# Q/K projection matmuls: contraction over each image's own 64 partitions, and both images projected in the same pipeline step

A Trainium2 kernel in raw Bass, reviewed for correctness before it was run.

## The reference

~~~python
import numpy as np
import jax
import jax.numpy as jnp
def _softmax(x, axis=-1):
    return jax.nn.softmax(x, axis=axis)
def _gelu(x):
    return jax.nn.gelu(x, approximate=True)
def _silu(x):
    return jax.nn.silu(x)
def _sigmoid(x):
    return jax.nn.sigmoid(x)
def _layernorm(x, axis=-1, eps=1e-05):
    m = jnp.mean(x, axis=axis, keepdims=True)
    v = jnp.var(x, axis=axis, keepdims=True)
    return (x - m) / jnp.sqrt(v + eps)
def _scatter_add(tgt, idx, src, axis=0):
    return tgt.at[idx].add(src)
def _segment_sum(src, seg, n):
    return jax.ops.segment_sum(src, seg, n)
kernel_name = 'mk_conv_seq_d2_conv_nchw256_r4_ece2c6'
def setup_inputs(seed: int=0):
    np.random.seed(seed)
    _w = jnp.asarray
    def _rec_inputs():
        import jax
        import jax.numpy as jnp
        _gk = jax.random.key(seed)
        x = -0.000125 + 0.9999 * jax.random.normal(jax.random.fold_in(_gk, 1), (32, 64, 16, 16), jnp.float32)
        return x
    x = _rec_inputs()
    def _L0_conv_setup():
        import jax, jax.numpy as jnp
        from jax import lax
        import numpy as np
        key = jax.random.key(seed)
        k1, k2, k3 = jax.random.split(key, 3)
        B, C, H, W = (32, 64, 16, 16)
        KC, KS = (5, 5)
        x = jax.random.normal(k1, (B, C, H, W), dtype=jnp.float32)
        w_c = jax.random.normal(k2, (1, 1, KC), dtype=jnp.float32) * 0.3
        w_s = jax.random.normal(k3, (1, 2, KS, KS), dtype=jnp.float32) * 0.2
        return {'x': x, 'w_c': w_c, 'w_s': w_s}
    _L0_conv_all = _L0_conv_setup()
    _L0_conv_in = {k: v for k, v in _L0_conv_all.items() if k in ('w_c', 'w_s')}
    del _L0_conv_all
    def _L1_conv_setup():
        import math
        import jax, jax.numpy as jnp
        import numpy as np
        CHANNELS = 64
        NUM_HEADS = 4
        GROUPS = 32
        EPS = 1e-05
        key = jax.random.key(seed)
        ks = jax.random.split(key, 7)
        b, c, h, w = (8, CHANNELS, 48, 48)
        return {'x': jax.random.normal(ks[0], (b, c, h, w), dtype=jnp.float32), 'gn_w': jax.random.uniform(ks[1], (c,), dtype=jnp.float32), 'gn_b': jax.random.normal(ks[2], (c,), dtype=jnp.float32) * 0.02, 'qkv_w': jax.random.normal(ks[3], (3 * c, c), dtype=jnp.float32) * (1.0 / math.sqrt(c)), 'qkv_b': jax.random.normal(ks[4], (3 * c,), dtype=jnp.float32) * 0.02, 'proj_w': jax.random.normal(ks[5], (c, c), dtype=jnp.float32) * (1.0 / math.sqrt(c)), 'proj_b': jax.random.normal(ks[6], (c,), dtype=jnp.float32) * 0.02}
    _L1_conv_all = _L1_conv_setup()
    _L1_conv_in = {k: v for k, v in _L1_conv_all.items() if k in ('gn_w', 'gn_b', 'qkv_w', 'qkv_b', 'proj_w', 'proj_b')}
    del _L1_conv_all
    return {'x': x, 'L0_conv_w_c': _L0_conv_in['w_c'], 'L0_conv_w_s': _L0_conv_in['w_s'], 'L1_conv_gn_w': _L1_conv_in['gn_w'], 'L1_conv_gn_b': _L1_conv_in['gn_b'], 'L1_conv_qkv_w': _L1_conv_in['qkv_w'], 'L1_conv_qkv_b': _L1_conv_in['qkv_b'], 'L1_conv_proj_w': _L1_conv_in['proj_w'], 'L1_conv_proj_b': _L1_conv_in['proj_b']}
def reference(x, L0_conv_w_c, L0_conv_w_s, L1_conv_gn_w, L1_conv_gn_b, L1_conv_qkv_w, L1_conv_qkv_b, L1_conv_proj_w, L1_conv_proj_b):
    import jax
    import jax.numpy as jnp
    def _L0_conv_ref(x, w_c, w_s):
        import jax, jax.numpy as jnp
        from jax import lax
        import numpy as np
        y = jnp.mean(x, axis=(2, 3))
        y = lax.conv_general_dilated(y[:, None, :], w_c, (1,), 'SAME')[:, 0, :]
        yc = jax.nn.sigmoid(x * y[:, :, None, None])
        avg_out = jnp.mean(yc, axis=1, keepdims=True)
        max_out = jnp.max(yc, axis=1, keepdims=True)
        sa_in = jnp.concatenate([avg_out, max_out], axis=1)
        sa = jax.nn.sigmoid(lax.conv_general_dilated(sa_in, w_s, (1, 1), 'SAME'))
        return yc * sa + x
    def _L1_conv_ref(x, gn_w, gn_b, qkv_w, qkv_b, proj_w, proj_b):
        import math
        import jax, jax.numpy as jnp
        import numpy as np
        CHANNELS = 64
        NUM_HEADS = 4
        GROUPS = 32
        EPS = 1e-05
        b, c, h, w = x.shape
        nh = NUM_HEADS
        hd = c // nh
        hw = h * w
        xg = x.reshape(b, GROUPS, c // GROUPS, h, w)
        mean = jnp.mean(xg, axis=(2, 3, 4), keepdims=True)
        var = jnp.mean(jnp.square(xg - mean), axis=(2, 3, 4), keepdims=True)
        xn = (xg - mean) * jax.lax.rsqrt(var + EPS)
        xn = xn.reshape(b, c, h, w) * gn_w[None, :, None, None] + gn_b[None, :, None, None]
        qkv = jnp.einsum('bchw,oc->bohw', xn, qkv_w) + qkv_b[None, :, None, None]
        q, k, v = jnp.split(qkv, 3, axis=1)
        q = q.reshape(b, nh, hd, hw)
        k = k.reshape(b, nh, hd, hw)
        v = v.reshape(b, nh, hd, hw)
        scale = 1.0 / math.sqrt(hd)
        attn = jnp.einsum('bndi,bndj->bnij', q, k) * scale
        attn = jax.nn.softmax(attn, axis=-1)
        out = jnp.einsum('bnij,bndj->bndi', attn, v)
        out = out.reshape(b, c, h, w)
        out = jnp.einsum('bchw,oc->bohw', out, proj_w) + proj_b[None, :, None, None]
        return x + out
    def _gn(v, G=32, eps=1e-05):
        B_, C_, H_, W_ = v.shape
        g = v.reshape(B_, G, C_ // G, H_, W_)
        m = jnp.mean(g, axis=(2, 3, 4), keepdims=True)
        s = jnp.var(g, axis=(2, 3, 4), keepdims=True)
        return ((g - m) / jnp.sqrt(s + eps)).reshape(v.shape)
    def _ln_c(v, eps=1e-06):
        m = jnp.mean(v, axis=1, keepdims=True)
        s = jnp.var(v, axis=1, keepdims=True)
        return (v - m) / jnp.sqrt(s + eps)
    def _ln_t(v, eps=1e-05):
        m = jnp.mean(v, axis=-1, keepdims=True)
        s = jnp.var(v, axis=-1, keepdims=True)
        return (v - m) / jnp.sqrt(s + eps)
    def _to_tokens(v):
        B_, C_, H_, W_ = v.shape
        return v.reshape(B_, C_, H_ * W_).transpose(0, 2, 1)
    def _from_tokens(t, like):
        B_, C_, H_, W_ = like.shape
        return t.transpose(0, 2, 1).reshape(B_, C_, H_, W_)
    x = _L0_conv_ref(x, L0_conv_w_c, L0_conv_w_s)
    x = _L1_conv_ref(x, L1_conv_gn_w, L1_conv_gn_b, L1_conv_qkv_w, L1_conv_qkv_b, L1_conv_proj_w, L1_conv_proj_b)
    return x
_drawn_inputs = setup_inputs
def setup_inputs(seed=0):
    import zlib
    import numpy as np
    out = dict(_drawn_inputs(seed))
    spreads = {}
    factors = {'L0_conv_w_c': 6.445,
     'L0_conv_w_s': 15.909,
     'L1_conv_gn_b': 2.963,
     'L1_conv_qkv_b': 3.23,
     'L1_conv_proj_b': 2.797}
    for name, (base, spread) in spreads.items():
        noise = np.random.default_rng([zlib.crc32(name.encode()), seed]).standard_normal(out[name].shape)
        drawn = base * np.exp(spread * noise) if base else spread * noise
        out[name] = jnp.asarray(drawn.astype(out[name].dtype))
    for name, factor in factors.items():
        out[name] = (out[name] * factor).astype(out[name].dtype)
    return out
~~~

## The kernel before

This version passed the check below.

~~~python
from contextlib import ExitStack
import concourse.bass as bass
from concourse import mybir
F32 = mybir.dt.float32
BF16 = mybir.dt.bfloat16
ALU = mybir.AluOpType
ACT = mybir.ActivationFunctionType
AX = mybir.AxisListType
P = 128
IMAGES, C, SIDE = 32, 64, 16
N = SIDE * SIDE
PAIRS = IMAGES // 2
HEADS, HD = 4, 16
TILES = N // P
KS = 5
GROUP = 4
GROUPS = PAIRS // GROUP
SLOTS = 6
KQ = SLOTS * HD
UNITS = 2 * HEADS
RING = 4
EARLY = (0, 1, GROUP)
EPS = 1e-5
LEAD = HEADS
SCALE = float(HD) ** -0.5
KPAD = SIDE * (SIDE + KS - 1)
C_DX, C_BAND = 0, KS * SIDE
PADC = C + KS - 1
C_IDENT = C_BAND + 2 * PADC
C_MEAN = C_IDENT + P
C_GROUP = C_MEAN + 2
C_END = C_GROUP + P
TSTRIDE = KPAD + P
def program(nc, x, w_rows, vecs, w_all, select, consts, out):
    ctx = ExitStack()
    with ctx:
        def sb(name, shape, dt=F32):
            return ctx.enter_context(nc.sbuf_tensor(name, shape, dt))
        def sem(name):
            return ctx.enter_context(nc.semaphore(name))
        bank = [ctx.enter_context(nc.psum_tensor(f"bank{i}", [P, 512], F32)) for i in range(8)]
        parts_dram = nc.dram_tensor("parts_dram", [RING, 3, 2, HD, HEADS * 2 * N], BF16).ap()
        gate_dram = nc.dram_tensor("gate_dram", [IMAGES, N], F32).ap()
        xall = sb("xall", [P, PAIRS, N])
        ycall = sb("ycall", [P, PAIRS, N])
        gate = sb("gate", [P, PAIRS, N])
        con = sb("con", [P, C_END])
        wall = sb("wall", [P, 448])
        vec = sb("vec", [P, 5])
        wrow = sb("wrow", [P, KS + 2 * KS * KS])
        ident = con[:, C_IDENT:C_IDENT + P]
        groupavg = con[:, C_GROUP:C_GROUP + P]
        identb = sb("identb", [P, P], BF16)
        ysum = sb("ysum", [P, PAIRS])
        tapprod = sb("tapprod", [P, KS, P])
        band = sb("band", [P, P])
        yscale = sb("yscale", [P, PAIRS])
        bandprod = sb("bandprod", [P, 2 * KS * SIDE * KS])
        bandrow = sb("bandrow", [P, TILES, 2, KS * SIDE])
        toep = sb("toep", [P, 2 * TILES * TSTRIDE])
        junk = sb("junk", [P, 1])
        maps = sb("maps", [P, TILES, 2, IMAGES])
        gate_s = sb("gate_s", [IMAGES, 2, N])
        sel = sb("sel", [2 * GROUP, 2 * P])
        warm = sb("warm", [P, 512], BF16)
        pbias = sb("pbias", [P, 1])
        bn6 = sb("bn6", [P, 6])
        mv = sb("mv", [P, 2])
        gmv = sb("gmv", [P, 2])
        sq = sb("sq", [P, 1])
        negvar = sb("negvar", [P, 1])
        vareps = sb("vareps", [P, 1])
        gna = sb("gna", [P, 1])
        gnb = sb("gnb", [P, 1])
        xn = sb("xn", [P, RING, N])
        z32 = sb("z32", [P, 2 * N])
        rest = sb("rest", [P, 2 * N])
        parts = sb("parts", [P, RING, 3, 2 * N], BF16)
        qs = sb("qs", [P, RING, HEADS, 2, N], BF16)
        ks = sb("ks", [P, RING, HEADS, 2, N], BF16)
        negmax = sb("negmax", [P, RING, HEADS, 2, TILES], BF16)
        maxrow = sb("maxrow", [16, RING, P], BF16)
        pt = sb("pt", [P, UNITS, TILES, N])
        vs = sb("vs", [P, RING, TILES, 2, HEADS, 2 * HD])
        rstd = sb("rstd", [P, 1])
        mhalf = sb("mhalf", [P, 1])
        eps = sb("eps", [P, 1])
        o_tok = sb("otok", [P, 2 * N // 32, 32])
        orec = sb("orec", [P, 2 * N // 32])
        onorm = sb("onorm", [P, 2 * N])
        yo = sb("yo", [P, RING, N])
        b_qk, b_v, b_p, w_gn, b_gn = (vec[:, i:i + 1] for i in range(5))
        w_qk = [wall[:, a * P:(a + 1) * P] for a in range(2)]
        w_v = wall[:, 256:384]
        w_p = wall[:, 384:448]
        yconv_bank, gate_bank = [bank[2], bank[6]], {0: bank[3], 1: bank[4], GROUP: bank[2]}
        s_bank = [bank[0], bank[1]]
        st_bank = [bank[2], bank[3]]
        o_bank = bank[4]
        z_bank = bank[5]
        v_psum = bank[6][:, 0:256]
        mt_psum = bank[6][0:16, 320:384].bitcast(BF16)
        y_psum = bank[7][:, 0:256]
        gs_psum = bank[7][:, 0:2]
        rows_in, con_in, ident_in, wall_in, vec_in, sel_in = sem("rows_in"), sem("con_in"), sem("ident_in"), sem("wall_in"), sem("vec_in"), sem("sel_in")
        x_in = [sem(f"x_in{g}") for g in range(GROUPS)]
        mhalf_ready, eps_ready = sem("mhalf_ready"), sem("eps_ready")
        identb_ready, fixed_ready = sem("identb_ready"), sem("fixed_ready")
        ysum_ready, yconv_ready, ys_ready = sem("ysum_ready"), sem("yconv_ready"), sem("ys_ready")
        yc_ready, yt_ready, maps_done = sem("yc_ready"), sem("yt_ready"), sem("maps_done")
        warm_ready, spread_ready = sem("warm_ready"), sem("spread_ready")
        prod_ready, band_ready, toep_zero, toep_in = sem("prod_ready"), sem("band_ready"), sem("toep_zero"), sem("toep_in")
        tapprod_ready, tap_ready, tables_ready = sem("tapprod_ready"), sem("tap_ready"), sem("tables_ready")
        sconv_ready, gate_ready = sem("sconv_ready"), sem("gate_ready")
        gate_out = [sem("gate_out0"), sem("gate_out1")]
        gate_in = [sem(f"gate_in{g}") for g in range(GROUPS)]
        pb_ready, pbias_ready = sem("pb_ready"), sem("pbias_ready")
        u_ready, x1_ready = sem("u_ready"), sem("x1_ready")
        gn_stat, gn_var, gn_shift = sem("gn_stat"), sem("gn_var"), sem("gn_shift")
        gs_ready, xn_ready = sem("gs_ready"), sem("xn_ready")
        z_ready, v_ready = sem("z_ready"), sem("v_ready")
        p1_ready, z32_ready = sem("p1_ready"), sem("z32_ready")
        split_step = sem("split_step")
        parts_out, stack_in = sem("parts_out"), [sem(f"stack_in{r}") for r in range(RING)]
        s_ready, max_done = sem("s_ready"), sem("max_done")
        mt_ready, mrow_ready, mrow_in = sem("mt_ready"), sem("mrow_ready"), sem("mrow_in")
        st_ready, exp_done = sem("st_ready"), sem("exp_done")
        vs_ready, pv_done = sem("vs_ready"), sem("pv_done")
        norm_step, y_ready = sem("norm_step"), sem("y_ready")
        sq_ready, negvar_ready, vareps_ready, rstd_ready, gn_scale = sem("sq_ready"), sem("negvar_ready"), sem("vareps_ready"), sem("rstd_ready"), sem("gn_scale")
        yo_ready, out_ready = sem("yo_ready"), sem("out_ready")
        stored = sem("stored")
        def wait(eng, semaphore, value):
            if not isinstance(value, int) or value > 0:
                eng.wait_ge(semaphore, value)
        def at(t, p):
            return t[:, p, :] if isinstance(p, int) else t[:, bass.ds(p, 1), :].rearrange("p a n -> p (a n)")
        AHEAD, BEHIND = 5, 2
        LOOP_FROM, LOOP_TO = 2, 10
        def stands_in(aside, k, u):
            if isinstance(k, int) and (k, u) in aside:
                aside[k, u]()
        def pipeline(eng, turn):
            def peeled(turns):
                for k in turns:
                    turn(k, lambda d, k=k: (k + d) % RING, lambda d, k=k: 0 <= k + d < PAIRS,
                         lambda d, k=k: (k + d) // RING + 1)
            peeled(range(-AHEAD, LOOP_FROM))
            with eng.Fori(0, (LOOP_TO - LOOP_FROM) // RING, 1) as laps:
                for j in range(LOOP_FROM, LOOP_FROM + RING):
                    turn(laps * RING + j, lambda d, j=j: (j + d) % RING, lambda d: True,
                         lambda d, j=j: laps + ((j + d) // RING + 1))
            peeled(range(LOOP_TO, PAIRS + BEHIND))
        def gate_write(eng, chunk, first, last):
            eng.wait_ge(gate_ready, chunk + 1)
            eng.dma_start(gate_dram[first:last, :], gate_s[0:last - first, chunk, :]).then_inc(gate_out[chunk], 16)
        def gate_read(eng, g):
            eng.wait_ge(gate_out[min(g, 1)], 16)
            for a in range(2):
                src = gate_dram[2 * g * GROUP:2 * (g + 1) * GROUP, :].rearrange("(q i) n -> i q n", i=2)[a]
                eng.dma_start(gate[C * a:C * (a + 1), g * GROUP:(g + 1) * GROUP, :],
                              src.unsqueeze(0).broadcast_to([C, GROUP, N])).then_inc(gate_in[g], 16)
        block = ctx.enter_context(nc.Block())
        @block.sync
        def _(sp):
            sp.dma_start(wrow[:, :], w_rows.partition_broadcast(P)).then_inc(rows_in, 16)
            sp.dma_start(con[:, 0:C_IDENT], consts[:, 0:C_IDENT]).then_inc(con_in, 16)
            for g in range(GROUPS):
                sp.dma_start(xall[:, g * GROUP:(g + 1) * GROUP, :],
                             x[2 * g * GROUP:2 * (g + 1) * GROUP].rearrange("(g i) c n -> (i c) g n", i=2)).then_inc(x_in[g], 16)
                if g == 0:
                    sp.dma_start(sel[:, :], select).then_inc(sel_in, 16)
                    sp.dma_start(con[:, C_IDENT:C_END], consts[:, C_IDENT:C_END]).then_inc(ident_in, 16)
            sp.wait_ge(toep_zero, 1)
            sp.wait_ge(band_ready, 2)
            for y in range(SIDE // TILES):
                r = slice(SIDE * y, SIDE * (y + 1))
                dst = toep[r, :].rearrange("p (a c) -> p a c", c=TSTRIDE)[:, :, y * SIDE:(y + KS) * SIDE]
                sp.dma_start(dst, bandrow[r, :, :, :].rearrange("p t m n -> p (t m) n")).then_inc(toep_in, 16)
            sp.dma_start(wall[:, :], w_all).then_inc(wall_in, 16)
            sp.dma_start(vec[:, :], vecs).then_inc(vec_in, 16)
            gate_write(sp, 0, 0, 2 * GROUP)
            gate_read(sp, 0)
            aside = {(-1, 1): lambda: gate_read(sp, 2), (0, 1): lambda: gate_read(sp, 3)}
            def turn(k, slot, has, lap):
                stands_in(aside, k, 0)
                if has(0):
                    wait(sp, mrow_ready, k + 1)
                    sp.dma_start(qs[KQ:KQ + 1, slot(0), :, :, :].rearrange("p h a (t n) -> p (h a t) n", t=TILES),
                                 maxrow[:, slot(0), :]).then_inc(mrow_in, 16)
                if has(2):
                    r = slot(2)
                    wait(sp, parts_out, 16 * (k + 3))
                    for first, q_parts, k_part in ((0, 3, 0), (3, 2, 1), (5, 1, 2)):
                        rows = slice(first * HD, (first + q_parts) * HD)
                        src_q = parts_dram[r, 0:q_parts, 0, :, :].rearrange("s d n -> d s n")
                        src_k = parts_dram[r, k_part, 1, :, :].unsqueeze(1).broadcast_to([HD, q_parts, HEADS * 2 * N])
                        sp.dma_start(qs[rows, r, :, :, :].rearrange("p h a n -> p (h a n)"), src_q).then_inc(stack_in[r], 16)
                        sp.dma_start(ks[rows, r, :, :, :].rearrange("p h a n -> p (h a n)"), src_k).then_inc(stack_in[r], 16)
                stands_in(aside, k, 1)
                if has(3):
                    r = slot(3)
                    wait(sp, split_step, 3 * (k + 4))
                    sp.dma_start(parts_dram[r].rearrange("s g d (h n) -> (g d h) s n", h=HEADS), parts[:, r, :, :]).then_inc(parts_out, 16)
                if has(-2):
                    wait(sp, out_ready, k - 1)
                    if isinstance(k, int):
                        dst = out[2 * (k - 2):2 * (k - 1)].rearrange("i c n -> (i c) n")
                    else:
                        dst = out[bass.ds(2 * (k - 2), 2)].rearrange("i c n -> (i c) n")
                    sp.dma_start(dst, at(xall, k - 2)).then_inc(stored, 16)
            pipeline(sp, turn)
            sp.wait_ge(stored, 16 * PAIRS)
        @block.gpsimd
        def _(pool):
            nc.gpsimd.memset(eps[:, :], EPS).then_inc(eps_ready, 1)
            nc.gpsimd.memset(mhalf[:, :], -0.5).then_inc(mhalf_ready, 1)
            nc.gpsimd.memset(warm[:, :], 0.0).then_inc(warm_ready, 1)
            nc.gpsimd.memset(toep[:, :], 0.0).then_inc(toep_zero, 1)
            pool.wait_ge(mhalf_ready, 1)
            pool.wait_ge(eps_ready, 1)
            pool.wait_ge(rows_in, 16)
            pool.wait_ge(con_in, 16)
            for d in range(KS):
                diagonal = con[:, C_BAND:C_IDENT].rearrange("p (i c) -> p i c", i=2)[:, :, d:d + C]
                nc.gpsimd.tensor_tensor(tapprod[:, d, :].rearrange("p (i c) -> p i c", i=2), diagonal,
                                        wrow[:, d:d + 1].unsqueeze(2).broadcast_to([P, 2, C]), ALU.mult).then_inc(tapprod_ready, 1)
            nc.gpsimd.memset(vs[:, :, :, :, :, :].rearrange("p r t a h d -> p (r t a h) d")[:, :, HD:2 * HD], 1.0).then_inc(fixed_ready, 1)
            pool.wait_ge(fixed_ready, 1)
            nc.gpsimd.memset(ks[KQ:KQ + 1, :, :, :, :], 1.0).then_inc(fixed_ready, 1)
            pool.wait_ge(fixed_ready, 2)
            pool.wait_ge(vec_in, 16)
            def turn(k, slot, has, lap):
                if has(5) and not (isinstance(k, int) and k + 5 in EARLY):
                    if isinstance(k, int) and k + 4 in EARLY:
                        pool.wait_ge(x1_ready, k + 5)
                    for g in [(k + 5) // GROUP] if isinstance(k, int) else range(1, GROUPS):
                        pool.wait_ge(gate_in[g], 32)
                    nc.gpsimd.tensor_tensor(at(ycall, k + 5), at(ycall, k + 5), at(gate, k + 5), ALU.mult).then_inc(u_ready, 1)
                    pool.wait_ge(u_ready, k + 6)
                    nc.gpsimd.tensor_tensor(at(xall, k + 5), at(ycall, k + 5), at(xall, k + 5), ALU.add).then_inc(x1_ready, 1)
                if has(4):
                    wait(pool, gn_var, k + 5)
                    nc.gpsimd.tensor_tensor(sq[:, :], gmv[:, 0:1], gmv[:, 0:1], ALU.mult).then_inc(sq_ready, 1)
                    wait(pool, sq_ready, k + 5)
                    nc.gpsimd.tensor_tensor(negvar[:, :], sq[:, :], gmv[:, 1:2], ALU.add).then_inc(negvar_ready, 1)
                    wait(pool, negvar_ready, k + 5)
                    nc.gpsimd.tensor_tensor(vareps[:, :], eps[:, :], negvar[:, :], ALU.subtract).then_inc(vareps_ready, 1)
                    wait(pool, vareps_ready, k + 5)
                    nc.gpsimd.tensor_tensor(rstd[:, :], vareps[:, :], mhalf[:, :], ALU.pow).then_inc(rstd_ready, 1)
                on_pool = has(3) and not (isinstance(k, int) and k + 3 == 0)
                if on_pool:
                    r = slot(3)
                    wait(pool, p1_ready, k + 4)
                    wait(pool, z32_ready, k + 4)
                    wait(pool, split_step, 3 * (k + 3))
                    nc.gpsimd.tensor_tensor(rest[:, :], z32[:, :], parts[:, r, 0, :], ALU.subtract).then_inc(split_step, 1)
                    wait(pool, split_step, 3 * (k + 3) + 1)
                if has(4):
                    wait(pool, rstd_ready, k + 5)
                    wait(pool, xn_ready, k + 4)
                    nc.gpsimd.tensor_tensor(gna[:, :], rstd[:, :], w_gn, ALU.mult).then_inc(gn_scale, 1)
                if on_pool:
                    nc.gpsimd.tensor_scalar(parts[:, r, 1, :], rest[:, :], 1.0, 0.0, ALU.mult, ALU.add).then_inc(split_step, 1)
                    wait(pool, split_step, 3 * (k + 3) + 2)
                    nc.gpsimd.tensor_tensor(parts[:, r, 2, :], rest[:, :], parts[:, r, 1, :], ALU.subtract).then_inc(split_step, 1)
                if has(-2) and not (isinstance(k, int) and k - 2 == PAIRS - 1):
                    wait(pool, yo_ready, k - 1)
                    nc.gpsimd.tensor_tensor(at(xall, k - 2), yo[:, slot(-2), :], at(xall, k - 2), ALU.add).then_inc(out_ready, 1)
            pipeline(pool, turn)
        @block.scalar
        def _(act):
            act.wait_ge(mhalf_ready, 1)
            nc.scalar.activation(junk[:, :], mhalf[:, :], ACT.Sigmoid).then_inc(tables_ready, 1)
            def channel_gate(g):
                act.wait_ge(yconv_ready, g + 1)
                nc.scalar.activation(yscale[:, g * GROUP:(g + 1) * GROUP], yconv_bank[g % 2][:, g * GROUP:(g + 1) * GROUP],
                                     ACT.Copy, scale=1.0 / N).then_inc(ys_ready, 1)
                act.wait_ge(ys_ready, g + 1)
                for p in range(g * GROUP, (g + 1) * GROUP):
                    nc.scalar.activation(ycall[:, p, :], xall[:, p, :], ACT.Sigmoid,
                                         scale=yscale[:, p:p + 1]).then_inc(yc_ready, 1)
            def spatial_gate(chunk, images):
                act.wait_ge(sconv_ready, chunk + 1)
                nc.scalar.activation(gate_s[0:images, chunk, :], bank[4][0:images, 0:N], ACT.Sigmoid).then_inc(gate_ready, 1)
            act.wait_ge(ident_in, 16)
            nc.scalar.copy(identb[:, :], ident).then_inc(identb_ready, 1)
            channel_gate(0)
            channel_gate(1)
            spatial_gate(0, 2 * GROUP)
            channel_gate(2)
            channel_gate(3)
            act.wait_ge(pbias_ready, 1)
            def rest_of_gates():
                spatial_gate(1, IMAGES - 2 * GROUP)
                gate_write(act, 1, 2 * GROUP, IMAGES)
            def exp_table():
                act.wait_ge(tables_ready, 1)
                nc.scalar.activation(junk[:, :], mhalf[:, :], ACT.Exp).then_inc(tables_ready, 1)
            aside = {(-2, 3): rest_of_gates, (-1, 0): lambda: gate_read(act, 1), (-1, 3): exp_table}
            def turn(k, slot, has, lap):
                for u in range(UNITS):
                    stands_in(aside, k, u)
                    if u == 0 and has(0):
                        wait(act, mt_ready, k + 1)
                        nc.scalar.copy(maxrow[:, slot(0), :], mt_psum).then_inc(mrow_ready, 1)
                    if u == 5 and has(4):
                        wait(act, gn_shift, k + 5)
                        nc.scalar.activation(xn[:, slot(4), :], at(xall, k + 4), ACT.Identity, bias=gnb[:, 0:1], scale=gna[:, 0:1]).then_inc(xn_ready, 1)
                    if has(-1 if u < LEAD else 0):
                        wait(act, st_ready, UNITS * k + u - LEAD + 1)
                        if u == 0:
                            wait(act, pv_done, 2 * (k - 1))
                        if u == LEAD:
                            wait(act, pv_done, 2 * k - 1)
                        nc.scalar.activation(pt[:, (u + LEAD) % UNITS, :, :].rearrange("p t n -> p (t n)"), st_bank[u % 2][:, :],
                                             ACT.Exp, scale=SCALE).then_inc(exp_done, 1)
                    if u == 0 and has(3):
                        wait(act, z_ready, k + 4)
                        wait(act, parts_out, 16 * k)
                        nc.scalar.activation(parts[:, slot(3), 0, :], z_bank[:, :], ACT.Identity, bias=b_qk).then_inc(p1_ready, 1)
                    if u == 1 and has(3):
                        wait(act, split_step, 3 * (k + 2) + 1)
                        nc.scalar.activation(z32[:, :], z_bank[:, :], ACT.Identity, bias=b_qk).then_inc(z32_ready, 1)
                    if u == 2 and has(1):
                        wait(act, v_ready, k + 2)
                        nc.scalar.copy(vs[:, slot(1), :, :, :, :].rearrange("p t a h d -> p (t a h) d")[:, :, 0:HD],
                                       v_psum.rearrange("p (g d) -> p g d", d=HD)).then_inc(vs_ready, 1)
                    if u == 4 and has(-2) and not (isinstance(k, int) and k - 2 == PAIRS - 1):
                        wait(act, y_ready, k - 1)
                        if not has(3):
                            wait(act, out_ready, k - 5)
                        nc.scalar.activation(yo[:, slot(-2), :], y_psum, ACT.Identity, bias=pbias[:, 0:1]).then_inc(yo_ready, 1)
            pipeline(act, turn)
        @block.vector
        def _(dve):
            dve.wait_ge(rows_in, 16)
            dve.wait_ge(con_in, 16)
            rows = 2 * KS
            dx_mask = con[:, C_DX:C_DX + SIDE * KS].rearrange("p (x d) -> p x d", d=KS).unsqueeze(1).broadcast_to([P, rows, SIDE, KS])
            dx_w = wrow[:, KS:KS + rows * KS].rearrange("p (r d) -> p r d", d=KS).unsqueeze(2).broadcast_to([P, rows, SIDE, KS])
            nc.vector.tensor_tensor(bandprod[:, :].rearrange("p (r x d) -> p r x d", r=rows, d=KS), dx_mask, dx_w,
                                    ALU.mult).then_inc(prod_ready, 1)
            dve.wait_ge(prod_ready, 1)
            nc.vector.tensor_reduce(bandrow[:, 0, :, :].rearrange("p m n -> p (m n)"),
                                    bandprod[:, :].rearrange("p (n d) -> p n d", d=KS), AX.X, ALU.add).then_inc(band_ready, 1)
            dve.wait_ge(band_ready, 1)
            nc.vector.tensor_copy(bandrow[:, 1, :, :], bandrow[:, 0, :, :]).then_inc(band_ready, 1)
            dve.wait_ge(tapprod_ready, KS)
            nc.vector.tensor_reduce(band[:, :], tapprod[:, :, :].rearrange("p d c -> p c d"), AX.X, ALU.add).then_inc(tap_ready, 1)
            def ysums(g):
                dve.wait_ge(x_in[g], 16)
                nc.vector.tensor_reduce(ysum[:, g * GROUP:(g + 1) * GROUP], xall[:, g * GROUP:(g + 1) * GROUP, :],
                                        AX.X, ALU.add).then_inc(ysum_ready, 1)
            def channel_maps(first, last):
                for p in range(first, last):
                    dve.wait_ge(yt_ready, p + 1)
                    product = bank[p % 4][:, 0:2 * (P + 2)].rearrange("p (t n) -> p t n", t=TILES)
                    nc.vector.tensor_reduce(maps[:, :, 1, 2 * p:2 * p + 2],
                                            product[:, :, 0:P].rearrange("p t (i c) -> p t i c", c=C),
                                            AX.X, ALU.max).then_inc(maps_done, 1)
                    nc.vector.tensor_copy(maps[:, :, 0, 2 * p:2 * p + 2], product[:, :, P:P + 2]).then_inc(maps_done, 1)
            def early_x1(p):
                dve.wait_ge(spread_ready, EARLY.index(p) + 1)
                if p == GROUP:
                    dve.wait_ge(x1_ready, p)
                nc.vector.tensor_tensor(ycall[:, p, :], ycall[:, p, :], gate_bank[p][:, 0:N], ALU.mult).then_inc(u_ready, 1)
                dve.wait_ge(u_ready, p + 1)
                nc.vector.tensor_tensor(xall[:, p, :], ycall[:, p, :], xall[:, p, :], ALU.add).then_inc(x1_ready, 1)
            aside = {(-5, 0): lambda: early_x1(0), (-4, 0): lambda: early_x1(1), (-1, 0): lambda: early_x1(GROUP), (-4, 7): lambda: channel_maps(4, 8),
                     (-3, 2): lambda: channel_maps(8, 10), (-3, 3): lambda: channel_maps(10, 12), (-3, 7): lambda: channel_maps(12, 16)}
            ysums(0)
            ysums(1)
            channel_maps(0, GROUP)
            ysums(2)
            ysums(3)
            dve.wait_ge(pb_ready, 1)
            dve.wait_ge(vec_in, 16)
            nc.vector.tensor_tensor(pbias[:, :], bank[5][:, 0:1], b_p, ALU.add).then_inc(pbias_ready, 1)
            def turn(k, slot, has, lap):
                def last(d):
                    return isinstance(k, int) and k + d == PAIRS - 1
                def gn_stats(i):
                    p = k + 5
                    if i == 0:
                        wait(dve, x1_ready, p + 1)
                        op = nc.vector.bn_stats(bn6[:, :], at(xall, p))
                    elif i == 1:
                        op = nc.vector.bn_aggr(mv[:, :], bn6[:, :])
                    else:
                        wait(dve, gn_stat, 3 * p + 2)
                        op = nc.vector.scalar_tensor_tensor(mv[:, 1:2], mv[:, 0:1], mv[:, 0:1], mv[:, 1:2], ALU.mult, ALU.add)
                    op.then_inc(gn_stat, 1)
                def gn_group(i):
                    p = k + 4
                    if True:
                        wait(dve, gs_ready, p + 1)
                        wait(dve, gn_shift, p)
                        op = nc.vector.tensor_scalar(gmv[:, :], gs_psum, -1.0, None, ALU.mult)
                    op.then_inc(gn_var, 1)
                def gn_shifts():
                    wait(dve, gn_scale, k + 5)
                    nc.vector.scalar_tensor_tensor(gnb[:, :], gmv[:, 0:1], gna[:, 0:1], b_gn, ALU.mult, ALU.add).then_inc(gn_shift, 1)
                def norm(i, d, image=None):
                    steps, sums = 4 * (k + d), 2 * (k + d + 1)
                    cols, blocks = slice(0, 2 * N), slice(0, 2 * N // 32)
                    if image is not None:
                        steps, sums = steps + 4 * image, sums - 1 + image
                        cols, blocks = slice(image * N, (image + 1) * N), slice(image * N // 32, (image + 1) * N // 32)
                    if i == 0:
                        wait(dve, pv_done, sums)
                        if image == 0:
                            dve.wait_ge(norm_step, steps)
                        op = nc.vector.transpose(o_tok[:, blocks, :].rearrange("p b c -> p (b c)"), o_bank[:, cols])
                    else:
                        wait(dve, norm_step, steps + i)
                        if i == 1:
                            op = nc.vector.reciprocal(orec[:, blocks], o_tok[:, blocks, HD])
                        elif i == 2:
                            op = nc.vector.tensor_tensor(o_tok[:, blocks, 0:HD], o_tok[:, blocks, 0:HD],
                                                         orec[:, blocks].unsqueeze(2).broadcast_to([P, blocks.stop - blocks.start, HD]), ALU.mult)
                        else:
                            if image == 0:
                                dve.wait_ge(y_ready, k + d)
                            op = nc.vector.transpose(onorm[:, cols], o_tok[:, blocks, :].rearrange("p b c -> p (b c)"))
                    op.then_inc(norm_step, 1)
                for u in range(UNITS):
                    stands_in(aside, k, u)
                    if has(1):
                        wait(dve, s_ready, UNITS * (k + 1) + u + 1)
                        nc.vector.tensor_reduce(negmax[:, slot(1), u % HEADS, u // HEADS, :],
                                                s_bank[u % 2][:, :].rearrange("p (t n) -> p t n", t=TILES),
                                                AX.X, ALU.max, negate=True).then_inc(max_done, 1)
                    if u == 0 and has(4):
                        gn_group(u)
                    if u <= 2 and has(-2):
                        norm(u + 1, -2, 1 if last(-2) else None)
                    if u == 2 and isinstance(k, int) and k + 3 == 0:
                        dve.wait_ge(p1_ready, 1)
                        dve.wait_ge(z32_ready, 1)
                        nc.vector.tensor_tensor(rest[:, :], z32[:, :], parts[:, 0, 0, :], ALU.subtract).then_inc(split_step, 1)
                        dve.wait_ge(split_step, 1)
                        nc.vector.tensor_copy(parts[:, 0, 1, :], rest[:, :]).then_inc(split_step, 1)
                        dve.wait_ge(split_step, 2)
                        nc.vector.tensor_tensor(parts[:, 0, 2, :], rest[:, :], parts[:, 0, 1, :], ALU.subtract).then_inc(split_step, 1)
                    if u == 3 and has(5):
                        gn_stats(0)
                    if u == 4:
                        if has(5):
                            wait(dve, gn_stat, 3 * (k + 5) + 1)
                        if has(4):
                            gn_shifts()
                        if has(5):
                            gn_stats(1)
                    if u == 5 and has(5):
                        gn_stats(2)
                    if u == 4 and last(-1):
                        for i in range(4):
                            norm(i, -1, 0)
                    if u == 7 and has(-1):
                        norm(0, -1, 1 if last(-1) else None)
                    if u == 4 and last(-2):
                        dve.wait_ge(y_ready, PAIRS)
                        dve.wait_ge(out_ready, PAIRS - 1)
                        nc.vector.scalar_tensor_tensor(xall[:, PAIRS - 1, :], y_psum, pbias[:, 0:1], xall[:, PAIRS - 1, :],
                                                       ALU.add, ALU.add).then_inc(out_ready, 1)
            pipeline(dve, turn)
        @block.tensor
        def _(pe):
            def keep_busy(count, bank=bank[3]):
                for _ in range(count):
                    pe.matmul(bank[:, :], warm[:, 0:P], warm[:, :], start=True, stop=True)
            pe.wait_ge(warm_ready, 1)
            keep_busy(18, bank[5])
            def channel_conv(g):
                pe.wait_ge(ysum_ready, g + 1)
                if g >= 2:
                    pe.wait_ge(ys_ready, g - 1)
                pe.matmul(yconv_bank[g % 2][:, g * GROUP:(g + 1) * GROUP], band[:, :], ysum[:, g * GROUP:(g + 1) * GROUP],
                          start=True, stop=True).then_inc(yconv_ready, 1)
            def transposes(g):
                for p in range(g * GROUP, (g + 1) * GROUP):
                    pe.wait_ge(yc_ready, p + 1)
                    if p >= 4:
                        pe.wait_ge(maps_done, 2 * (p - 3))
                    if p == 6:
                        pe.wait_ge(ys_ready, 3)
                    if p == 7:
                        pe.wait_ge(u_ready, 1)
                    for t in range(TILES):
                        mm = pe.matmul(bank[p % 4][:, t * (P + 2):(t + 1) * (P + 2)], ycall[:, p, t * P:(t + 1) * P],
                                       con[:, C_IDENT:C_GROUP], start=True, stop=True)
                    mm.then_inc(yt_ready, 1)
            def spatial_conv(chunk, first, last):
                pe.wait_ge(maps_done, last)
                for t in range(TILES):
                    for m in range(2):
                        c = (2 * t + m) * TSTRIDE - t * P + KS // 2 * SIDE
                        mm = pe.matmul(bank[4][0:last - first, 0:N], maps[:, t, m, first:last], toep[:, c:c + N],
                                       start=(t == 0 and m == 0), stop=(t == TILES - 1 and m == 1))
                mm.then_inc(sconv_ready, 1)
            def spread_gate(p, chunk):
                pe.wait_ge(gate_ready, chunk + 1)
                pe.wait_ge(sel_in, 16)
                first = p % GROUP * P
                pe.matmul(gate_bank[p][:, 0:N], sel[:, first:first + P], gate_s[0:2 * GROUP, chunk, :],
                          start=True, stop=True).then_inc(spread_ready, 1)
            def transposes_2_3():
                transposes(2)
                transposes(3)
            aside = {(-5, 0): lambda: transposes(1), (-3, 2): transposes_2_3,
                     (-2, 2): lambda: spatial_conv(1, 2 * GROUP, IMAGES), (-2, 3): lambda: keep_busy(4), (-2, 4): lambda: spread_gate(GROUP, 1), (-1, 0): lambda: keep_busy(3),
                     (-4, 0): lambda: keep_busy(8, bank[5])}
            aside.update({(-1, u): lambda: keep_busy(2) for u in range(1, UNITS)})
            aside.update({(0, u): lambda: keep_busy(1, bank[4]) for u in range(UNITS)})
            pe.wait_ge(tap_ready, 1)
            channel_conv(0)
            pe.wait_ge(ident_in, 16)
            keep_busy(2, bank[5])
            channel_conv(1)
            keep_busy(3, bank[5])
            transposes(0)
            pe.wait_ge(toep_in, 16 * SIDE // TILES)
            spatial_conv(0, 0, 2 * GROUP)
            channel_conv(2)
            channel_conv(3)
            pe.wait_ge(wall_in, 16)
            pe.wait_ge(vec_in, 16)
            for a in range(2):
                mm = pe.matmul(bank[5][64 * a:64 * a + 64, 0:1], w_p, b_v, start=True, stop=True)
            mm.then_inc(pb_ready, 1)
            spread_gate(0, 0)
            spread_gate(1, 0)
            pe.wait_ge(identb_ready, 1)
            pe.wait_ge(fixed_ready, 2)
            pe.wait_ge(pbias_ready, 1)
            def turn(k, slot, has, lap):
                def s(u):
                    a, h = u // HEADS, u % HEADS
                    wait(pe, max_done, UNITS * (k + 1) + u - 1)
                    if u == 0:
                        wait(pe, stack_in[slot(1)], lap(1) * 96)
                    for t in range(TILES):
                        mm = pe.matmul(s_bank[u % 2][:, t * N:(t + 1) * N], qs[0:KQ, slot(1), h, a, t * P:(t + 1) * P],
                                       ks[0:KQ, slot(1), h, a, :], start=True, stop=True)
                    mm.then_inc(s_ready, 1)
                def st(u):
                    d, unit = (-1, u + LEAD) if u < LEAD else (0, u - LEAD)
                    a, h = unit // HEADS, unit % HEADS
                    wait(pe, exp_done, UNITS * k + u - LEAD - 1)
                    if unit == 0:
                        wait(pe, mrow_in, 16 * (k + 1))
                    for t in range(TILES):
                        mm = pe.matmul(st_bank[u % 2][:, t * N:(t + 1) * N], ks[0:KQ + 1, slot(d), h, a, t * P:(t + 1) * P],
                                       qs[0:KQ + 1, slot(d), h, a, :], start=True, stop=True)
                    mm.then_inc(st_ready, 1)
                def pv(a, t):
                    if t == 0:
                        wait(pe, exp_done, UNITS * (k - 1) + HEADS * (a + 1))
                        if a == 1 and isinstance(k, int) and k == PAIRS:
                            pe.wait_ge(norm_step, 4 * (k - 1) + 1)
                        if a == 0:
                            wait(pe, norm_step, 4 * (k - 2) + 1)
                            wait(pe, vs_ready, k)
                    for h in range(HEADS):
                        mm = pe.matmul(o_bank[32 * h:32 * h + 32, a * N:(a + 1) * N], vs[:, slot(-1), t, a, h, :],
                                       pt[:, HEADS * a + h, t, :], start=(t == 0), stop=(t == TILES - 1))
                    if t == TILES - 1:
                        mm.then_inc(pv_done, 1)
                def qk(a):
                    d = 4 - a
                    if a == 0:
                        wait(pe, xn_ready, k + 5)
                        wait(pe, z32_ready, k + 4)
                    mm = pe.matmul(z_bank[:, a * N:(a + 1) * N], w_qk[a], xn[:, slot(d), :], start=True, stop=True)
                    if a == 1:
                        mm.then_inc(z_ready, 1)
                def v():
                    wait(pe, mrow_ready, k + 1)
                    for t in range(TILES):
                        mm = pe.matmul(v_psum[:, t * P:(t + 1) * P], xn[:, slot(1), t * P:(t + 1) * P], w_v, start=True, stop=True)
                    mm.then_inc(v_ready, 1)
                def proj():
                    wait(pe, norm_step, 4 * PAIRS + 4 if isinstance(k, int) and k == PAIRS + 1 else 4 * (k - 1))
                    if has(4):
                        wait(pe, gn_var, k + 5)
                    else:
                        wait(pe, yo_ready, k - 2)
                    for a in range(2):
                        mm = pe.matmul(y_psum[64 * a:64 * a + 64, :], w_p, onorm[:, a * N:(a + 1) * N], start=True, stop=True)
                    mm.then_inc(y_ready, 1)
                def groupstats():
                    wait(pe, gn_stat, 3 * (k + 6))
                    wait(pe, gn_var, k + 5)
                    wait(pe, yo_ready, k - 1)
                    mm = pe.matmul(gs_psum, groupavg, mv[:, :], start=True, stop=True)
                    mm.then_inc(gs_ready, 1)
                def maxt():
                    wait(pe, max_done, UNITS * (k + 1))
                    wait(pe, vs_ready, k + 1)
                    mm = pe.transpose(mt_psum, negmax[:, slot(0), :, :, :].rearrange("p h a t -> p (h a t)"), identb[:, :])
                    mm.then_inc(mt_ready, 1)
                for u in range(UNITS):
                    stands_in(aside, k, u)
                    if has(1):
                        s(u)
                    if has(-1 if u < LEAD else 0):
                        st(u)
                    if u == 0 and has(0):
                        maxt()
                    if u == 0 and has(3):
                        qk(1)
                    if u == 1 and has(1):
                        v()
                    if u in (2, 3) and has(-1):
                        pv(0, u - 2)
                    if u == 4 and has(-2):
                        proj()
                    if u in (5, 6) and has(-1):
                        pv(1, u - 5)
                    if u == 7 and has(5):
                        groupstats()
                    if u == 7 and has(4):
                        qk(0)
            pipeline(pe, turn)
def constants():
    import numpy as np
    c = np.zeros((P, C_END), np.float32)
    i, j = np.arange(P)[:, None], np.arange(P)[None, :]
    c[:, C_IDENT:C_IDENT + P] = i == j
    for r in range(P):
        c[r, C_BAND + r // C * PADC + r % C + KS // 2] = 1
    xp, d = np.arange(SIDE)[:, None], np.arange(KS)[None, :]
    for r in range(P):
        c[r, C_DX:C_DX + SIDE * KS] = (r % SIDE - xp + KS // 2 == d).reshape(-1)
    c[:, C_GROUP:C_GROUP + P] = 0.5 * (i // 2 == j // 2)
    c[:, C_MEAN:C_MEAN + 2] = (i // C == np.arange(2)[None, :]) / C
    sel = (np.arange(2 * GROUP)[:, None] == np.arange(2 * P)[None, :] // C).astype(np.float32)
    return c, sel
def kernel(x, L0_conv_w_c, L0_conv_w_s, L1_conv_gn_w, L1_conv_gn_b, L1_conv_qkv_w, L1_conv_qkv_b, L1_conv_proj_w, L1_conv_proj_b):
    import numpy as np
    import concourse.bacc as bacc
    from concourse.bass_utils import run_bass_kernel_spmd
    x, w_c, w_s, gn_w, gn_b, qkv_w, qkv_b, proj_w, proj_b = (np.asarray(a) for a in (
        x, L0_conv_w_c, L0_conv_w_s, L1_conv_gn_w, L1_conv_gn_b, L1_conv_qkv_w, L1_conv_qkv_b, L1_conv_proj_w, L1_conv_proj_b))
    w_rows = np.concatenate([w_c.reshape(-1), w_s[0, :, ::-1, :].reshape(-1)])
    qk = qkv_w[:2 * C].reshape(2, HEADS, HD, C).transpose(3, 0, 2, 1).reshape(C, 2 * C)
    w_all = np.zeros((P, 448), np.float32)
    w_all[0:C, 0:128] = qk
    w_all[C:P, 128:256] = qk
    w_all[0:C, 256:320] = qkv_w[2 * C:].T
    w_all[C:P, 320:384] = qkv_w[2 * C:].T
    vecs = np.zeros((P, 5), np.float32)
    vecs[:, 0] = qkv_b[:2 * C].reshape(2, HEADS, HD).transpose(0, 2, 1).reshape(-1)
    for h in range(HEADS):
        w_all[32 * h:32 * h + HD, 384:448] = proj_w[:, h * HD:(h + 1) * HD].T
        vecs[32 * h:32 * h + HD, 1] = qkv_b[2 * C + h * HD:2 * C + (h + 1) * HD]
    for i, v in ((2, proj_b), (3, gn_w), (4, gn_b)):
        vecs[0:C, i] = v
        vecs[C:P, i] = v
    con, sel = constants()
    arrays = {"x": x.reshape(IMAGES, C, N), "w_rows": w_rows, "vecs": vecs, "w_all": w_all, "select": sel, "consts": con}
    nc = bacc.Bacc("TRN2", target_bir_lowering=False, num_devices=1)
    args = [nc.dram_tensor(n, list(a.shape), F32, kind="ExternalInput").ap() for n, a in arrays.items()]
    out = nc.dram_tensor("out", [IMAGES, C, N], F32, kind="ExternalOutput").ap()
    program(nc, *args, out)
    r = run_bass_kernel_spmd(nc, [{n: np.ascontiguousarray(a) for n, a in arrays.items()}], core_ids=[0])
    return r.results[0]["out"].reshape(IMAGES, C, SIDE, SIDE)
~~~

## The change

The Q/K projection used to contract over all 128 partitions with half of each weight block zero. It now takes only the 64 partitions that hold the image being projected, so each image uses its own half of the PE array's rows. The two image projections are issued back to back in one turn, so they can overlap and `z_ready` fires earlier for the ScalarE evacuation. Results, buffers and semaphore totals are meant to stay as they were.

~~~diff
--- before.py
+++ after.py
@@ -567,13 +567,13 @@
                                        pt[:, HEADS * a + h, t, :], start=(t == 0), stop=(t == TILES - 1))
                     if t == TILES - 1:
                         mm.then_inc(pv_done, 1)
                 def qk(a):
-                    d = 4 - a
                     if a == 0:
                         wait(pe, xn_ready, k + 5)
                         wait(pe, z32_ready, k + 4)
-                    mm = pe.matmul(z_bank[:, a * N:(a + 1) * N], w_qk[a], xn[:, slot(d), :], start=True, stop=True)
+                    c = slice(C * a, C * (a + 1))
+                    mm = pe.matmul(z_bank[:, a * N:(a + 1) * N], w_qk[a][c, :], xn[c, slot(4), :], start=True, stop=True)
                     if a == 1:
                         mm.then_inc(z_ready, 1)
                 def v():
                     wait(pe, mrow_ready, k + 1)
@@ -607,10 +607,8 @@
                     if has(-1 if u < LEAD else 0):
                         st(u)
                     if u == 0 and has(0):
                         maxt()
-                    if u == 0 and has(3):
-                        qk(1)
                     if u == 1 and has(1):
                         v()
                     if u in (2, 3) and has(-1):
                         pv(0, u - 2)
@@ -621,8 +619,9 @@
                     if u == 7 and has(5):
                         groupstats()
                     if u == 7 and has(4):
                         qk(0)
+                        qk(1)
             pipeline(pe, turn)
 def constants():
     import numpy as np
     c = np.zeros((P, C_END), np.float32)
~~~

## The check

The check is the build for the chip, then a run in the instruction-level simulator with its race detector on. The run must end, and the outputs must be finite and agree with the reference within bounds. The ways it can end:

A. it passes
B. a data race: two accesses to the same memory (SBUF, PSUM or DRAM) that nothing orders, a PSUM bank conflict among them
C. a semaphore race: a wait that different increments can meet, or an increment or clear that is not ordered with a wait and can change what the wait sees
D. deadlock or hang: instructions wait on each other for ever, whether the build finds the cycle, the simulator stops, or the run times out
E. NaN or inf turns up in an output or on the way
F. wrong values: finite, but they differ from the reference by more than the check allows
G. a read of memory that was never written or still holds another tile's data, or an access out of bounds
H. the build refuses the kernel: no space, an operand or instruction that the hardware rules do not allow, or a check of the builder such as low-precision accumulation
I. the chip stops the program with an error

## The review, before the run

**Riskiest: two row tiles into one PSUM bank.** `qk(0)` now reads `w_qk[0][0:64, :]` and `xn[0:64, slot(4), :]`. `qk(1)` reads partitions 64:128 of both. These occupy disjoint row groups of the PE array.

Both have M=128, so both write all four quadrants of `z_bank` (`bank[5]`), at columns 0:256 and 256:512 of the same 2 KiB bank. No instruction or wait stands between the calls. The only waits are on `xn_ready` and `z32_ready`, before `qk(0)`.

The Trainium skill's PSUM page says different row tiles may not access one PSUM bank at the same time, and that software must synchronise them. It reports a collision error for such writes into one bank × quadrant at four or more fp32 columns. Disjoint columns do not help, since the hazard goes by bank and quadrant. Here each matmul writes 256 columns.

The TensorE page adds that matmuls on distinct row groups start about 4 ns apart. In-order issue therefore does not separate these two.

The old code was immune. Both matmuls used K=128 with zero-padded weights, so they shared every row group and serialised. No other adjacent matmuls in the kernel use disjoint row groups:
- `s` and `st` start at partition 0 with 96 or 97 rows.
- `pv`, `proj` and the bias product tile columns, with K=128.
- `spread_gate` uses rows 0:8 beside full-row or same-row work.

The earlier pass therefore says nothing about this case. Whether the simulator's detector covers PE against PE is the open point.

**`z_bank` against ScalarE.** `qk(0)` for pair k+4 waits `z32_ready >= k+4`. That means both reads of pair k+3 are done, because ACT issues `parts[..., 0, :]` before `z32`. `qk(1)` follows in PE order. Safe.

**`z_ready` counts.** `has(4)` holds for k = -4..11, giving 16 increments. ACT waits `k + 4` for k = -3..12, which is 1..16. Pair p's increment now comes at turn p-4 instead of p-3, and no wait value changes.

**Deadlock.** `qk` at turn k needs `z32_ready >= k+4` from ACT turn k, u=1. That needs `z_ready >= k+4`, now issued at PE turn k-1. The dependency moves earlier and closes no cycle. The first turn waits `z32_ready` for 0, which `wait` skips.

**`xn` ring.** `wait(pe, xn_ready, k + 5)` covers both halves of pair k+4. The slot is rewritten at ACT turn k+4, u=5. By then ACT has passed `z_ready >= k+5` and `v_ready >= k+5`. Safe.

**Ordering lost with the move.** `z_ready` no longer implies that PE has reached the next turn's `s`, `st` and `maxt`. ACT guards those separately with `mt_ready`, `st_ready`, `parts_out` and `split_step`. Safe.

**Other users of `bank[5]`.** `keep_busy(8, bank[5])` runs at (-4, 0), before the first `qk` at u=7. The `pb` result is read before `pbias_ready`. Safe.

**Written bits.** Both matmuls use `start=True, stop=True`. The second clears bits but leaves the first's data, and neither accumulates. This is unchanged.

**Operands.** Stationary and moving start together at partition 0 or 64. Output is [128, 256] fp32 in one bank, and K=64 at partition 64 is a legal row tile. `y_psum[64 * a:...]` already slices an AP by partition. `slot(4)` is an integer in the loop too.

**Numerics.** `w_all[0:C, 0:128]` and `w_all[C:P, 128:256]` hold the same weights. Only products with exact zeros are dropped. No uninitialised read is added.

**Least trusted place.** The adjacent `qk(0)` and `qk(1)` at `u == 7`: disjoint row groups, one bank, no semaphore. If the detector treats all PE matmuls as ordered, nothing else found here fails.

Chances: A 0.36, B 0.53, C 0.01, D 0.02, E 0.01, F 0.02, G 0.01, H 0.02, I 0.02.

Forecast: B.

## The result

The version failed with a data race.

~~~text
PsumBankConflict: PSUM bank conflict (core 0): PE WRITE(bank5) and the earlier PE WRITE(bank5) both use PSUM bank 5, partitions 0-31, and nothing orders them: the earlier instruction is PE instruction #62 and engine PE is only synchronized with PE instructions through #52. PSUM collision: two Tensor Engine matmuls from different row tiles (stationary operands at SBUF partitions 0 and 64, tiling mode 64x128) write the same PSUM bank quadrant (partitions 0-127 and 0-127) without ordering. The PE array runs different row tiles of one tiling mode concurrently; on trn2 this is NRT error 1004 (PSUM_COLLISION) at 4 or more fp32 columns per matmul and silently wrong sums at 1-2 columns. Order the two with a semaphore wait, or put them on different banks. (neuron-cc's scheduler fences such pairs, in a pass concourse does not run; Tile serializes the accesses to each PSUM bank.)
Prior Instruction I-2143 :  PE Matmult wait:S[xn_ready]>=1 out=[dt.float32@bank5_set:[[512, 128], [1, 256]]] in=[dt.float32@xn_set:[[1024, 64], [1, 256]], dt.float32@wall_set:[[448, 64], [1, 128]]] start_tensor_calc=True stop_tensor_calc=True tile_size=(64, 128) tile_position=(0, 0) 
Current Instruction I-2144 :  PE Matmult out=[dt.float32@bank5_set+256:[[512, 128], [1, 256]]] in=[dt.float32@xn_set+65536:[[1024, 64], [1, 256]], dt.float32@wall_set+28800:[[448, 64], [1, 128]]] start_tensor_calc=True stop_tensor_calc=True tile_size=(64, 128) tile_position=(64, 0)  update:S[z_ready]++1
~~~

## Why

The fault is in `qk` and in nothing the rest of the diff touches. `c = slice(C * a, C * (a + 1))` turns the two projections into matmuls over different halves of the array's rows. For a = 0 the operands are `w_qk[0][0:64, :]` and `xn[0:64, slot(4), :]`. For a = 1 they start at partition 64.

The tool prints the same thing. It gives `tile_size=(64, 128) tile_position=(0, 0)` and then `tile_position=(64, 0)`. The offsets fit: 65536 is 64 rows of 1024 in `xn`. 28800 is 64 rows of 448 plus 128 columns in `wall`.

Both matmuls have 128 stationary columns, so both write partitions 0-127 of `z_bank`, which is `bank[5]`. One takes columns 0:256 and the other takes columns 256:512 (`@bank5_set+256`). The columns are disjoint, but the conflict is counted by bank and quadrant, so that does not help.

The prior instruction waits on `xn_ready` for 1. Since `qk(0)` waits for `k + 5`, this is turn k = -4, pair 0, the first time the function runs. The `z32_ready` wait there is for 0 and is skipped. `qk(1)` carries no wait at all, only `mm.then_inc(z_ready, 1)`. Engine order is the only thing between the two. The tool does not accept it for different row tiles, because the array runs such tiles concurrently.

The move of `qk(1)` from `u == 0` of the next turn to `u == 7` is not what makes pair 0 fail. In the earlier version at turn -3, `has(1)`, `has(-1)` and `has(0)` are all false, and `aside` on the tensor engine has no entry for (-4, 7) or (-3, 0). So `qk(1)` came right after `qk(0)` for that pair too. That version passed because both matmuls used all 128 rows, with the unused half of each weight block zero. The new slices alone therefore suffice for the reported conflict. Moving the call back while keeping the slices would leave pair 0 as it is. This follows from the code; it was not run.

No repair is shown. The smallest one that the evidence supports is to give the matmul full rows again, `w_qk[a]` and `xn[:, slot(4), :]`, and to keep both calls at `u == 7` (not run). Both matmuls then belong to one row tile. `v()` and `s(u)` already issue two consecutive matmuls with the same rows into one bank without a wait, and that passed. This removes the cause, but it gives up the row tiling that the change wanted.

A second repair keeps the 64-row slices. `qk(0)` increments a new semaphore, and the tensor engine waits for `k + 5` on it before `qk(1)` (not run). There is one increment per turn for k = -4 to 11, so the counts run from 1 to 16. It should cure the conflict, but the two projections then run one after the other. The tool's other suggestion, a different bank, is harder here because all eight banks already have users.

The run stopped at the first pair, so it does not settle whether anything later would fail. It also does not show whether pairs 2 and up would be ordered under the old placement with the new slices, where other matmuls lie between the two; for pair 1, as for pair 0, none do.

## On a chip

It would do harm on a chip: the Trainium skill's page "PSUM — Partial Sum Buffer" reports measurements on trn2 in which two TensorE writes from different row tiles of one tiling mode into the same bank and quadrant raise error 1004 from four fp32 columns per matmul upward. Each matmul here writes 256 columns, and the tool's message names the same status; this kernel itself was not run on a chip.

## The review in hindsight

The review was right in both the letter and the cause. The deciding step was to set the rows and the outputs side by side: "These occupy disjoint row groups of the PE array", and then "Both have M=128, so both write all four quadrants of `z_bank`". It added that disjoint columns do not help and that in-order issue does not separate the two.

It also explained correctly why the earlier pass proved nothing about this case: both matmuls "used K=128 with zero-padded weights". Its main doubt was whether the detector covers one engine against itself, and the run answers that it does.

One point could have been sharper. It names the least trusted place as "The adjacent `qk(0)` and `qk(1)` at `u == 7`", which reads as if the new placement mattered. Counting the skipped work at turn -3 shows that the pair was already adjacent for pair 0 before the change, so for that pair the row slices alone were the new ingredient.

## What to carry to other kernels

When a change narrows a matmul's contraction to part of the 128 partitions, write down for each pair of matmuls that write one bank, near or far, the start partition of the operands, the tiling mode, the bank and the output quadrants. Different row tiles of one tiling mode that write one bank and quadrant need a semaphore wait between them that the earlier one's completion satisfies, or an explicit drain, or separate banks; disjoint columns and issue order are not enough. Zero-padded full-row operands can look like waste and yet be what keeps two matmuls on the same row tile.
